# A change to a kernel

A Trainium2 kernel in raw Bass for eight cores. Each change is traced through the code before it is run; then its result is given, and at the end why.

## The inputs

From the reference program:

~~~python
kernel_name = 'mk_seq_preln_d1_jaxref_2048_a7bc33'
def setup_inputs(seed: int = 0):
    np.random.seed(seed)
    _w = jnp.asarray
    def _L0_attn_setup():
        import jax, jax.numpy as jnp
        import numpy as np
        import math
        B, T, D = (2, 2048, 2048)
        H, G, DQ, DV = (16, 4, 128, 128)
        REP = H // G
        ROPE_THETA = 10000.0
        def _rope(x):
            t = x.shape[2]
            inv_freq = 1.0 / ROPE_THETA ** (jnp.arange(0, DQ, 2, dtype=jnp.float32) / DQ)
            freqs = jnp.arange(t, dtype=jnp.float32)[:, None] * inv_freq[None, :]
            freqs = jnp.repeat(freqs, 2, axis=-1)
            cos, sin = (jnp.cos(freqs), jnp.sin(freqs))
            x2 = x.reshape(*x.shape[:-1], DQ // 2, 2)
            rot = jnp.stack([-x2[..., 1], x2[..., 0]], axis=-1).reshape(x.shape)
            return x * cos + rot * sin
        def _alibi(t):
            slopes = 2.0 ** (-jnp.arange(1, H + 1, dtype=jnp.float32) * 8.0 / H)
            pos = jnp.arange(t, dtype=jnp.float32)
            diff = jnp.abs(pos[:, None] - pos[None, :])
            return -diff[None, :, :] * slopes[:, None, None]
        key = jax.random.key(seed)
        ks = jax.random.split(key, 5)
        s = 0.02
        return {'hidden_states': jax.random.normal(ks[0], (B, T, D), jnp.float32), 'Wq': jax.random.normal(ks[1], (D, H * DQ), jnp.float32) * s, 'Wk': jax.random.normal(ks[2], (D, G * DQ), jnp.float32) * s, 'Wv': jax.random.normal(ks[3], (D, G * DV), jnp.float32) * s, 'Wo': jax.random.normal(ks[4], (H * DV, D), jnp.float32) * s, 'bo': jnp.zeros((D,), jnp.float32)}
    _L0_attn_in = _L0_attn_setup()
    def _L0_ffn_setup():
        import jax, jax.numpy as jnp
        import numpy as np
        GROUP_SIZE = 64
        def ternary_quant(w_fp32, g=GROUP_SIZE):
            w = w_fp32.astype(jnp.bfloat16)
            w_g = w.reshape(-1, g)
            scale = jnp.clip(jnp.mean(jnp.abs(w_g), axis=-1, keepdims=True), 1e-08, None)
            q = jnp.clip(jnp.round(w_g / scale), -1, 1)
            w_hat = (q * scale).reshape(w.shape)
            return w + jax.lax.stop_gradient(w_hat - w)
        def rms_norm(x):
            eps = jnp.finfo(x.dtype).eps.astype(jnp.float32)
            xf = x.astype(jnp.float32)
            inv = jax.lax.rsqrt(jnp.mean(xf * xf, axis=-1, keepdims=True) + eps)
            return (xf * inv).astype(x.dtype)
        key = jax.random.key(seed)
        k1, k2, k3 = jax.random.split(key, 3)
        B, S, D = (2, 2048, 2048)
        H = 4 * D
        x = jax.random.normal(k1, (B, S, D), dtype=jnp.float32).astype(jnp.bfloat16)
        w_gate_up = jax.random.normal(k2, (2 * H, D), dtype=jnp.float32) * 0.02
        w_proj = jax.random.normal(k3, (D, H), dtype=jnp.float32) * 0.02
        return {'x': x, 'w_gate_up': w_gate_up, 'w_proj': w_proj}
    _L0_ffn_in = _L0_ffn_setup()
    _d = {
        "L0_attn_hidden_states": _L0_attn_in["hidden_states"],
        "L0_attn_Wq": _L0_attn_in["Wq"],
        "L0_attn_Wk": _L0_attn_in["Wk"],
        "L0_attn_Wv": _L0_attn_in["Wv"],
        "L0_attn_Wo": _L0_attn_in["Wo"],
        "L0_attn_bo": _L0_attn_in["bo"],
        "L0_ffn_w_gate_up": _L0_ffn_in["w_gate_up"],
        "L0_ffn_w_proj": _L0_ffn_in["w_proj"],
    }
    _x0 = _d["L0_attn_hidden_states"]
    _d["L0_attn_hidden_states"] = jax.random.normal(jax.random.fold_in(jax.random.key(seed), 1), (2, 4096, 2048), dtype=_x0.dtype)
    del _x0
    return _d
~~~

## The kernel

This version passes the check below. Parts that the changes do not touch are left out, as marked.

~~~python
import numpy as np
import ml_dtypes
from contextlib import ExitStack
import concourse.bass as bass
import concourse.mybir as mybir
F32 = mybir.dt.float32
BF16 = mybir.dt.bfloat16
AF = mybir.ActivationFunctionType
ALU = mybir.AluOpType
AX = mybir.AxisListType
BF = ml_dtypes.bfloat16
SOFTCAP = 30.0
ROPE_THETA = 10000.0
LN_EPS = 1e-5
RMS_EPS = float(np.finfo(np.float32).eps)
SCALE_MIN = float(np.float32(BF(1e-8)))
T, D, H, G, HFF = 4096, 2048, 16, 4, 8192
DC = D // 128
NT, NCH = T // 128, T // 512
ORDER = (2, 0, 3, 4, 1, 5, 6, 7)
NSTEP = 144
NSLOT = 8
OWN = 128 * NSLOT
GW = G * 128
REP = H // G
# ... lines 26 to 28 left out
NBLK = NB1 + DC * 4
BASE = 16512
KB = 1024
CS = 1.0 / (SOFTCAP * float(np.sqrt(128.0)))
SLOPES = [float(np.float32(2.0) ** np.float32(-(h + 1) * 8.0 / H)) for h in range(H)]
def tiles_of(lane):
    return [lane + 4 * k for k in range(8)] + [t for t in range(NT) if t % 4 != lane]
def quad(b):
    return (b, 8 + 3 * b, 9 + 3 * b, 10 + 3 * b)
def wo_dc(n):
    return n if n < DC else 2 * DC - 1 - n
def wo_slot(n):
    return n % 6 if n < DC else (wo_slot(2 * DC - 1 - n) if n < DC + 6 else wo_slot(n - 6))
def wo_loaded(n):
    return n < DC or n >= DC + 6
def wo_count(n):
    return sum(1 for k in range(n + 1) if wo_loaded(k) and wo_slot(k) == wo_slot(n))
GROUPS = ([(blk, tc) for tc in range(2) for blk in range(4)]
          + [(blk, tc) for blk in range(4, NB1) for tc in range(2)])
def done(blk):
    if blk < 4:
        return 5 + blk
    return 2 * blk + 2 if blk < NB1 else 2 * NB1 + blk - NB1 + 1
def gate_count(blk, tc):
    return blk + 1 + tc if blk >= 4 else 2 * tc + blk // 2 + 1
def up_count(blk, tc):
    return blk + tc if blk >= 5 else 2 * tc + blk // 2 + 1
def chunk_items(ci, kinds):
    return [(kind, ci, i) for kind in kinds for i in range(4)]
ITEMS = (chunk_items(0, "TK") + chunk_items(1, "TK") + chunk_items(0, "V") + chunk_items(1, "V")
         + [("Q", 1, h) for h in range(H)] + chunk_items(2, "TKV") + chunk_items(3, "TKV")
         + chunk_items(4, "TKV") + [("Q", 4, h) for h in range(H)]
         + chunk_items(5, "TKV") + chunk_items(6, "TKV") + chunk_items(7, "TKV"))
NPRE = 28
NFRONT = 4
SHARE = [4, 4, 4, 12]
for n_items, n_steps in ((12, 7), (40, 28), (12, 20), (12, 24)):
    SHARE += [n_items * (i + 1) // n_steps - n_items * i // n_steps for i in range(n_steps)]
SHARE += [0] * (NSTEP - len(SHARE))
STEPS = [(k, g, b) for k in range(NSLOT) for g in range(G) for b in range(k + 1)]
WFIRST = 176
WBESIDE = 14
def wo_quarter(w):
    i = w - WFIRST
    return divmod(i // 2, 4) if i >= 0 and i % 2 == 0 and i // 2 < 4 * WBESIDE else None
def place(item):
    return ITEMS.index(item)
def ended(item):
    return sum(1 for it in ITEMS[:place(item) + 1] if it[0] != "T")
def roped(item):
    return sum(1 for it in ITEMS[:place(item)] if it[0] in "KQ")
def valued(item):
    return sum(1 for it in ITEMS[:place(item)] if it[0] == "V")
def queried(item):
    return sum(1 for it in ITEMS[:place(item)] if it[0] == "Q")
def first_bank(item):
    return sum(2 if it[0] == "T" else 1 for it in ITEMS[:place(item)])
BANK_USE = [(it, j) for it in ITEMS for j in range(2 if it[0] == "T" else 1)]
def step_items(n):
    first = NPRE + sum(SHARE[:n])
    return ITEMS[first:first + SHARE[n]]
def diagonals(w):
    return sum(1 for v in range(w + 1) if STEPS[v // 2][0] == STEPS[v // 2][2])
def half_items(w):
    items = step_items(w // 2)
    cut = (len(items) + 1) // 2
    return items[cut:] if w % 2 else items[:cut]
def last_rotation(ci):
    return ("Q", ci, H - 1) if ci in (1, 4) else ("K", ci, 3)
def bf16_parts(v):
    v = np.asarray(v, dtype=np.float32)
    hi = v.astype(BF)
    r = v - hi.astype(np.float32)
    mid = r.astype(BF)
    return [hi, mid, (r - mid.astype(np.float32)).astype(BF)]
def x_slot(n):
    return n % 4 if n < 8 else n % 2
def x_count(n):
    return sum(1 for m in range(n + 1) if x_slot(m) == x_slot(n))
def x_before(n):
    return max([m for m in range(n) if x_slot(m) == x_slot(n)], default=-1)
def host_inputs(ins):
# ... lines 111 to 115 left out
    wv = np.asarray(ins["Wv"], dtype=np.float32).reshape(DC, 128, GW)
    wvt = np.ascontiguousarray(wv.transpose(1, 0, 2)).reshape(128, DC * GW)
    wq = np.asarray(ins["Wq"], dtype=np.float32).reshape(DC, 128, H, 128)[:, :, :, split]
# ... lines 119 to 130 left out
    for r, part in enumerate(bf16_parts(slope)):
        biasq[:, r], biasq[:, 3 + r] = part[:, None], part[:, None]
    for r, part in enumerate(bf16_parts(-slope[:, None] * p[None, :].astype(np.float32))):
# ... lines 134 to 136 left out
    for c in range(8):
# ... lines 138 to 141 left out
        xs = x[b][order, :]
        ang = order.astype(np.float64)[None, :] * inv[:, None]
        cos_fm = np.concatenate([np.cos(ang), np.cos(ang)]).astype(np.float32)
        sin_fm = np.concatenate([np.sin(ang), -np.sin(ang)]).astype(np.float32)
        near = np.array([tiles[t] - tiles[0] for t in quad(0)])
        dist = (128 * near[None, :, None] + p[:, None, None] - p[None, None, :]).reshape(128, 512)
        biask = np.zeros((4, 32, 8, 128), dtype=BF)
        biask[:, 0:3] = (128 * near[:, None] - 512 * np.arange(8)[None, :]).astype(BF)[:, None, :, None]
        biask[:, 3:6] = p.astype(BF)
        biask[:, 6:9] = 1.0
        biask = biask.reshape(128, 1024)
        in_maps.append(dict(
            x_all=xs, wq=wqt, wk=wkt, wv=wvt,
            wo=wot, bo_fm=bo_fm, wt=wt,
            cos_fm=cos_fm, sin_fm=sin_fm,
            ident=np.eye(128, dtype=BF), ones_sq=np.ones((128, 128), dtype=BF),
            blk4=np.kron(np.eye(32, dtype=np.float32), np.ones((4, 4), dtype=np.float32)).astype(BF),
            x_ofm=np.ascontiguousarray(
                xs[:OWN, :].T.reshape(128, DC, OWN).transpose(1, 0, 2)).reshape(D, OWN),
            biask=biask, biasq=biasq, causal=(dist <= 0).astype(BF),
        ))
    return in_maps
def assemble(results):
    out = np.empty((2, T, D), dtype=np.float32)
    for c in range(8):
        b, lane = c // 4, c % 4
        qall = (np.array(tiles_of(lane)[:NSLOT])[:, None] * 128 + np.arange(128)[None, :]).reshape(-1)
        out[b, qall, :] = results[c]["out_fm"].reshape(DC, 128, OWN).transpose(2, 1, 0).reshape(OWN, D)
    return out
SEMS = ("const wk0 wk1 wk2 wk3 wv atab tab xt0 xt1 xt2 xt3 wq0 wq1 wq2 bns bna half vareps rstd lnout ltp levac proj rope vevac "
        "qk tanh expo mask pv cevac dcopy recip ctx "
        "wo0 wo1 wo2 wo3 wo4 wo5 xin0 xin1 xin2 xin3 womm wores x1copy x1sq x1stat s2small s2rs ln2 x1store "
        "raw0 raw1 raw2 raw3 wpart wtot wsc wabs wsgn wmask wmul wq grp gate up sq sqmm "
        "r2small r2ln r2rs x1ld0 x1ld1 oscale oadd out0 out1").split()
def unit_stats(u):
    if u < 8:
        return (2 * u, 2 * u + 1)
    return (2 * u - 2, 2 * u - 1) if u >= 9 else ()
class Prog:
    pass
def build():
    nc = bass.Bass("TRN2", target_bir_lowering=False)
    P = Prog()
    P.nc = nc
    top = ExitStack()
    EI, EO = "ExternalInput", "ExternalOutput"
    ap = {}
    for n_, sh, dt_, kd in [
        ("x_all", [T, D], F32, EI),
        ("wq", [H * 128, DC * 128], F32, EI), ("wk", [G * 128, D], F32, EI),
        ("wv", [128, DC * GW], F32, EI), ("wo", [H * 128, D], F32, EI),
        ("bo_fm", [128, DC], F32, EI),
        ("wt", [NBLK * 128, 2048], F32, EI), ("x_ofm", [D, OWN], F32, EI),
        ("cos_fm", [128, T], F32, EI), ("sin_fm", [128, T], F32, EI),
        ("ident", [128, 128], BF16, EI), ("ones_sq", [128, 128], BF16, EI), ("blk4", [128, 128], BF16, EI),
        ("biask", [128, 1024], BF16, EI), ("biasq", [128, H * 128], BF16, EI), ("causal", [128, 512], BF16, EI),
        ("out_fm", [D, OWN], F32, EO),
        ("x1s", [D, OWN], F32, "Internal"),
    ]:
        ap[n_] = nc.dram_tensor(n_, sh, dt_, kind=kd).ap()
    P.ap = ap
    P.s = {s: top.enter_context(nc.semaphore(s)) for s in SEMS}
    P.pq = top.enter_context(nc.psum_tensor("pq4", [128, 2048], F32))
    P.p4 = top.enter_context(nc.psum_tensor("pf4t", [128, 512], F32))
    P.p5 = top.enter_context(nc.psum_tensor("pf5t", [128, 512], F32))
    P.p6 = top.enter_context(nc.psum_tensor("pf6t", [128, 512], F32))
    P.p7 = top.enter_context(nc.psum_tensor("pf7t", [128, 512], F32))
    b = {}
    P.b = b
    def at(off, name, shape, dtype):
        b[name] = nc.alloc_sbuf_tensor_at(name, shape, dtype, offset=BASE + off)
        size = shape[1] * (4 if dtype == F32 else 2)
        end = off + (size + 31) // 32 * 32
        assert BASE + end <= 229344, name
        return end
# ... lines 217 to 238 left out
    for n_ in ("cos", "sin"):
# ... lines 240 to 258 left out
    for n_ in ("smm", "smv", "smr", "tmpw0"):
# ... lines 260 to 268 left out
    for i in (0, 1):
        o = at(o, f"wpart{i}", [128, 128], F32)
    for i in range(4):
        o = at(o, f"wsc{i}", [128, 128], BF16)
        o = at(o, f"wth{i}", [128, 128], BF16)
    for i in (0, 1):
        o = at(o, f"sq{i}", [128, OWN], BF16)
    o = at(o, "ln2x", [128, DC * OWN], BF16)
    for i in range(4):
        o = at(o, f"raw{i}", [128, 2048], BF16)
    for i in range(4):
        o = at(o, f"aw{i}", [128, 2048], BF16)
    o = at(o, "hn", [128, NH2 * OWN], BF16)
    o = at(9 * KB, "rbc", [128, OWN], F32)
    for i in (0, 1):
        o = at(o, f"x1l{i}", [128, OWN], F32)
        o = at(o, f"obuf{i}", [128, 512], F32)
    block = top.enter_context(nc.Block())
    block.tensor(lambda e: pe_program(e, P))
    block.scalar(lambda e: act_program(e, P))
    block.vector(lambda e: dve_program(e, P))
    block.gpsimd(lambda e: pool_program(e, P))
    block.sync(lambda e: sp_program(e, P))
    top.close()
    return nc
def pf(P, i, tw=512):
    if i < 4:
        return P.pq[:, i * 512: i * 512 + tw]
    return (P.p4, P.p5, P.p6, P.p7)[i - 4][:, 0:tw]
def own(P, name, dc, tc):
    return P.b[name][:, dc * OWN + tc * 512: dc * OWN + tc * 512 + 512]
def x1_tile(P, dc, tc):
    o = tc * 512 * DC + dc * 512
    return P.b["x1"][:, o:o + 512]
def key_tile(P, g, st):
    o = (st // 4) * 2048 + g * 512 + (st % 4) * 128
    return P.b["kfm"][:, o:o + 128]
def value_tile(P, st):
    o = (7 - st // 4) * 2048 + (st % 4) * 512
    return P.b["vtm"][:, o:o + 512]
def q_cols(P, k, g):
    o = k * 2048 + g * 512
    return P.b["qctx"][:, o:o + 512]
def ctx_half(P, hc, tc):
    return P.b["qctx"][:, tc * 8192:(tc + 1) * 8192].rearrange("p (k f) -> p k f", f=2048)[:, :, hc * 128:hc * 128 + 128]
def lnfm(P, ci):
    return P.b["lnfm1" if ci == 0 else "lnfm0"]
def probs(P, w, i):
    return P.b[f"pr{w % 4}"][:, i * 512:(i + 1) * 512]
def chunk(P, k, c):
    return P.b[f"aw{k % 4}"][:, c * 128:(c + 1) * 128]
def sum_bank(P, k):
    return pf(P, (6 if k < 4 else 4) + k % 2)
def pe_program(e, P):
    s, b, pq = P.s, P.b, P.pq
    ident, ones = b["ident_sb"], b["ones_sq_sb"]
    e.wait_ge(s["const"], 64)
    def wait_bank(u):
        if u >= 2:
            (kind, ci, i), j = BANK_USE[u - 2]
            if kind == "T":
                e.wait_ge(s["levac"], 2 * (4 * ci + i) + j + 1)
            elif kind == "V":
                e.wait_ge(s["vevac"], valued((kind, ci, i)) + 1)
            else:
                e.wait_ge(s["rope"], 4 * roped((kind, ci, i)) + 3)
    def project(item):
        kind, ci, i = item
        u = first_bank(item)
        ln = lnfm(P, ci)
        if kind == "T":
            n = 4 * ci + i
            e.wait_ge(s["lnout"], n + 1)
            for j in range(2):
                wait_bank(u + j)
                tp = pf(P, 6 + (u + j) % 2).bitcast(BF16)
                for c in range(8):
                    m = e.transpose(tp[:, c * 128:(c + 1) * 128],
                                    b[f"ln1tm{n % 2}"][:, (8 * j + c) * 128:(8 * j + c + 1) * 128], ident[:])
                m.then_inc(s["ltp"], 1)
            return
        bank = pf(P, 6 + u % 2)
        wait_bank(u)
        if kind == "Q":
            n = queried(item)
            e.wait_ge(s[f"wq{n % 3}"], 16 * (n // 3 + 1))
            for dc in range(DC):
                m = e.matmul(bank, b[f"wqh{n % 3}"][:, dc * 128:(dc + 1) * 128], ln[:, dc * 512:(dc + 1) * 512],
                             start=(dc == 0), stop=(dc == DC - 1))
        elif kind == "K":
            if i == 0:
                e.wait_ge(s["levac"], 8 * ci + 8)
            if ci == 0:
                e.wait_ge(s[f"wk{i}"], 16)
            for dc in range(DC):
                m = e.matmul(bank, b["wkb"][:, i * D + dc * 128: i * D + dc * 128 + 128],
                             ln[:, dc * 512:(dc + 1) * 512], start=(dc == 0), stop=(dc == DC - 1))
        else:
            if ci == 0 and i == 0:
                e.wait_ge(s["wv"], 16)
            for dc in range(DC):
                m = e.matmul(bank, ln[:, dc * 512 + i * 128: dc * 512 + i * 128 + 128],
                             b["wvb"][:, dc * GW:(dc + 1) * GW], start=(dc == 0), stop=(dc == DC - 1))
        m.then_inc(s["proj"], 1)
# ... lines 373 to 387 left out
    def scores(w):
# ... lines 389 to 394 left out
        for j in range(2):
            r = 32 * (2 * half + j)
            e.matmul(pf(P, 2 * half + j), b["biask_sb"][r:r + 32, (k - bq) * 128:(k - bq + 1) * 128],
                     b["biasq_sb"][r:r + 32, g * 512:(g + 1) * 512], start=True, stop=False)
        e.wait_ge(s["rope"], 4 * roped(("Q", 4 if k >= 4 else 1, 4 * g + 3)) + 4)
        last = max(ORDER.index(st // 4) for st in quad(bq))
        e.wait_ge(s["rope"], 4 * roped(("K", last, g)) + 4)
# ... lines 402 to 424 left out
    for item in ITEMS[:NPRE]:
# ... lines 426 to 445 left out
    e.wait_ge(s["ctx"], 32)
    def block_sum(k):
        e.wait_ge(s["wabs"], k + 1)
        if k == 4:
            e.wait_ge(s["s2small"], 6)
        if k >= 2:
            e.wait_ge(s["wsc"], 2 * (k - 2) + 1)
        for c in range(4):
            m = e.matmul(sum_bank(P, k), b["blk4_sb"][:], b[f"aw{k % 4}"][:, c * 512:(c + 1) * 512],
                         start=(c == 0), stop=(c == 3))
        m.then_inc(s["wtot"], 1)
    def ln2_stat(n):
        dc = n % DC
        e.wait_ge(s["x1copy"], n + 1)
        if n == DC:
            e.wait_ge(s["s2small"], 2)
        e.matmul(pf(P, 4), b["ones_sq_sb"][:], b[f"x1b{n % 2}"][:], start=(dc == 0), stop=(dc == DC - 1))
        e.wait_ge(s["x1sq"], n + 1)
        e.matmul(pf(P, 5), b["ones_sq_sb"][:], b[f"x1q{n % 2}"][:], start=(dc == 0), stop=(dc == DC - 1)
                 ).then_inc(s["x1stat"], 1)
    for n in range(DC, 2 * DC):
# ... lines 467 to 481 left out
    def square_sum(hc):
        e.wait_ge(s["sq"], hc + 1)
        if hc == 0:
            e.wait_ge(s["wsc"], 8)
        for tc in range(2):
            m = e.matmul(pf(P, 6 + tc), b["ones_sq_sb"][:], b[f"sq{hc % 2}"][:, tc * 512: tc * 512 + 512],
                         start=(hc == 0), stop=(hc == NH2 - 1))
        m.then_inc(s["sqmm"], 1)
    for g, (blk, tc) in enumerate(GROUPS):
        if tc == 0 or blk < 4:
            e.wait_ge(s["wq"], blk + 1)
        if g < 4:
            e.wait_ge(s["wores"], 29 + g)
        else:
            pb, pt = GROUPS[g - 4]
            if pb % 2:
                e.wait_ge(s["up"], up_count(pb, pt))
            else:
                e.wait_ge(s["gate"], gate_count(pb, pt))
        for c in range(DC):
            if g == 0 or g == 4:
                e.wait_ge(s["ln2"], 32 * tc + 2 * c + 2)
            m = e.matmul(pf(P, g % 4), chunk(P, blk, c), own(P, "ln2x", c, tc), start=(c == 0), stop=(c == DC - 1))
            if c == (12 if blk < 4 else 4) and tc == 1 and blk >= 1:
                block_sum(blk + 3)
            if c == 8:
                if g == 0:
                    ln2_stat(30)
                    ln2_stat(31)
                if blk >= 4 and blk % 2 == 0 and tc == 0:
                    square_sum(blk // 2 - 2)
        m.then_inc(s["grp"], 1)
    for k in range(NB1, NBLK):
        db, sb = divmod(k - NB1, 4)
        e.wait_ge(s["wq"], k + 1)
        if sb == 0:
            if db == 0:
                e.wait_ge(s["gate"], gate_count(NB1 - 2, 1))
            elif db == 1:
                e.wait_ge(s["up"], up_count(NB1 - 1, 1))
            else:
                e.wait_ge(s["oscale"], 2 * (db - 1))
        for c in range(16):
            hc = 16 * sb + c
            for tc in range(2):
                if db == 0 and c == 15:
                    e.wait_ge(s["up"], up_count(2 * hc + 1, tc))
                m = e.matmul(pf(P, 2 * (db % 2) + tc), chunk(P, k, c), own(P, "hn", hc, tc),
                             start=(hc == 0), stop=(hc == NH2 - 1))
            if c == 7 and k in (NB1, NB1 + 2):
                square_sum(k // 2 - 2)
            if c == 10 and k + 3 < NBLK:
                block_sum(k + 3)
        m.then_inc(s["grp"], 1)
def act_program(e, P):
    s, b = P.s, P.b
    def project(item):
        kind, ci, i = item
        u = first_bank(item)
        if kind == "T":
            n = 4 * ci + i
            if i == 0 and ci >= 2:
                e.wait_ge(s["proj"], ended(item))
            for j in range(2):
                e.wait_ge(s["ltp"], 2 * n + j + 1)
                e.copy(out=lnfm(P, ci)[:].rearrange("p (dc n) -> p dc n", n=512)
                       [:, 8 * j:8 * j + 8, i * 128:(i + 1) * 128],
                       in_=pf(P, 6 + (u + j) % 2).bitcast(BF16).rearrange("p (k n) -> p k n", n=128)
                       ).then_inc(s["levac"], 1)
        elif kind == "V":
            e.wait_ge(s["proj"], ended(item))
            e.activation(out=value_tile(P, 4 * ORDER[ci] + i), in_=pf(P, 6 + u % 2), func=AF.Copy
                         ).then_inc(s["vevac"], 1)
    def leave(n):
        k, g, bq = STEPS[n]
        e.wait_ge(s["pv"], 2 * n + 2)
        e.activation(out=q_cols(P, k, g), in_=P.p4[:], func=AF.Copy).then_inc(s["cevac"], 1)
        if n >= 1:
            e.wait_ge(s["ctx"], 4 * k + g)
        e.activation(out=b["dsb"][:], in_=P.p5[:], func=AF.Copy).then_inc(s["dcopy"], 1)
    for item in ITEMS[:NPRE]:
        project(item)
    def expo(w):
        e.wait_ge(s["tanh"], w + 1)
        if w >= 4:
            e.wait_ge(s["pv"], w - 3)
        e.activation(out=b[f"pr{w % 4}"][:], in_=b[f"u{w % 2}"][:], func=AF.Exp, scale=SOFTCAP).then_inc(s["expo"], 1)
# ... lines 569 to 593 left out
    def weight_parts(k):
        e.wait_ge(s[f"raw{k % 4}"], 16 * (k // 4 + 1))
        if k >= 4:
            e.wait_ge(s["grp"], done(k - 4))
        e.activation(out=b[f"aw{k % 4}"][:], in_=b[f"raw{k % 4}"][:], func=AF.Abs).then_inc(s["wabs"], 1)
        e.wait_ge(s["wabs"], k + 1)
        e.activation(out=b[f"raw{k % 4}"][:], in_=b[f"raw{k % 4}"][:], func=AF.Sign).then_inc(s["wsgn"], 1)
    def half_rstd(tc):
        e.wait_ge(s["s2small"], 4 * tc + 4)
        e.activation(out=b["smr"][:], in_=b["smv"][:], func=AF.Ln).then_inc(s["s2rs"], 1)
        e.wait_ge(s["s2rs"], 2 * tc + 1)
        e.activation(out=b["smr"][:], in_=b["smr"][:], func=AF.Exp, scale=-0.5).then_inc(s["s2rs"], 1)
    def square(hc):
        e.wait_ge(s["up"], up_count(2 * hc + 1, 1))
        if hc >= 2:
            e.wait_ge(s["sqmm"], hc - 1)
        e.activation(out=b[f"sq{hc % 2}"][:], in_=b["hn"][:, hc * OWN:(hc + 1) * OWN], func=AF.Square
                     ).then_inc(s["sq"], 1)
    def residual_parts(n):
        x1 = x1_tile(P, wo_dc(n), n // DC)
        e.wait_ge(s["wores"], n + 1)
        if n >= 2:
            e.wait_ge(s["x1stat"], n - 1)
        e.activation(out=b[f"x1b{n % 2}"][:], in_=x1, func=AF.Copy).then_inc(s["x1copy"], 1)
        e.activation(out=b[f"x1q{n % 2}"][:], in_=x1, func=AF.Square).then_inc(s["x1sq"], 1)
# ... lines 619 to 628 left out
    for g, (blk, tc) in enumerate(GROUPS):
        if blk % 2 == 0:
            hc = blk // 2
            e.wait_ge(s["grp"], g + 1)
            if hc == 12 and tc == 0:
                e.wait_ge(s["ln2"], 4 * DC)
                e.wait_ge(s["x1store"], 32 * DC)
            e.activation(out=own(P, "hn", hc, tc), in_=pf(P, g % 4), func=AF.Silu).then_inc(s["gate"], 1)
        if tc == 1:
            weight_parts(blk + 4)
            if blk % 2 == 0 and blk >= 2:
                square(blk // 2 - 1)
    for k in range(NB1, NBLK):
        if k == NB1 + 3:
            for tc in range(2):
# ... lines 644 to 647 left out
                e.activation(out=rb, in_=rb, func=AF.Exp, scale=-0.5).then_inc(s["r2rs"], 1)
        if k + 4 < NBLK:
            weight_parts(k + 4)
        if k == NB1:
            square(k // 2 - 1)
def dve_program(e, P):
    s, b = P.s, P.b
    def group_scales(k):
        e.wait_ge(s["wtot"], k + 1)
        e.reduce_sum(b[f"wpart{k % 2}"][:].unsqueeze(2), sum_bank(P, k).rearrange("p (c j) -> p j c", c=4), axis=AX.X
                     ).then_inc(s["wpart"], 1)
        e.wait_ge(s["wpart"], k + 1)
        e.tensor_scalar(b[f"wsc{k % 4}"][:], b[f"wpart{k % 2}"][:], 1.0 / 64, SCALE_MIN, ALU.mult, ALU.max
                        ).then_inc(s["wsc"], 1)
        e.wait_ge(s["wsc"], 2 * k + 1)
        e.tensor_scalar(b[f"wth{k % 4}"][:], b[f"wsc{k % 4}"][:], 0.5, None, ALU.mult).then_inc(s["wsc"], 1)
    def ternary(k):
        a3 = b[f"aw{k % 4}"][:].rearrange("p (c j) -> p c j", c=16)
        e.wait_ge(s["wsc"], 2 * k + 2)
        e.wait_ge(s["wabs"], k + 1)
        e.tensor_tensor(a3, a3, b[f"wth{k % 4}"][:].unsqueeze(1).broadcast_to([128, 16, 128]), ALU.is_gt
                        ).then_inc(s["wmask"], 1)
        e.wait_ge(s["wmask"], k + 1)
        e.tensor_tensor(a3, a3, b[f"wsc{k % 4}"][:].unsqueeze(1).broadcast_to([128, 16, 128]), ALU.mult
                        ).then_inc(s["wmul"], 1)
        e.wait_ge(s["wmul"], k + 1)
        e.wait_ge(s["wsgn"], k + 1)
        e.tensor_mul(b[f"aw{k % 4}"][:], b[f"aw{k % 4}"][:], b[f"raw{k % 4}"][:]).then_inc(s["wq"], 1)
    def x_stats(n):
        x, st, mv = b[f"xt{x_slot(n)}"], b[f"bst{n % 2}"], b[f"mv{n % 4}"]
        e.wait_ge(s[f"xt{x_slot(n)}"], 16 * x_count(n))
        if n >= 2:
            e.wait_ge(s["bna"], n - 1)
        if n >= 4:
            e.wait_ge(s["lnout"], n - 3)
        for c in range(4):
            e.bn_stats(st[:, 6 * c:6 * c + 6], x[:, 512 * c:512 * c + 512]).then_inc(s["bns"], 1)
        e.wait_ge(s["bns"], 4 * n + 4)
        e.bn_aggr(mv[:], st[:]).then_inc(s["bna"], 1)
    def x_normal(n):
        e.wait_ge(s["rstd"], n + 1)
        if n >= 2:
            e.wait_ge(s["ltp"], 2 * (n - 2) + 2)
        e.tensor_scalar(b[f"ln1tm{n % 2}"][:], b[f"xt{x_slot(n)}"][:], b[f"mv{n % 4}"][:, 0:1], b[f"rs{n % 4}"][:],
                        ALU.subtract, ALU.mult).then_inc(s["lnout"], 1)
    def project(item):
        kind, ci, i = item
        if kind == "T":
            n = 4 * ci + i
            if n + 2 < NT:
                x_normal(n + 2)
            if n + 3 < NT:
                x_stats(n + 3)
            return
        if kind == "V":
            return
        r = roped(item)
        c = ORDER[ci]
        cos, sin = b["cos"], b["sin"]
        ps = pf(P, 6 + first_bank(item) % 2)
        if kind == "K" and i == 0:
            e.wait_ge(s["tab"], 32 * (ci + 1))
        e.wait_ge(s["proj"], ended(item))
        if r:
            e.wait_ge(s["rope"], 4 * r)
        e.tensor_tensor(b["rt1"][:], ps, cos[:], ALU.mult).then_inc(s["rope"], 1)
        e.tensor_tensor(b["rt2"][0:64, :], ps[64:128, :], sin[64:128, :], ALU.mult).then_inc(s["rope"], 1)
        e.tensor_tensor(b["rt2"][64:128, :], ps[0:64, :], sin[0:64, :], ALU.mult).then_inc(s["rope"], 1)
        e.wait_ge(s["rope"], 4 * r + 3)
        if kind == "K":
            o = c * 2048 + i * 512
            e.tensor_tensor(b["kfm"][:, o:o + 512], b["rt1"][:], b["rt2"][:], ALU.add).then_inc(s["rope"], 1)
        else:
            q4 = (b["qctx"][:, c * 8192:(c + 1) * 8192].rearrange("p (k f) -> p k f", f=2048)
                  [:, :, i * 128:(i + 1) * 128])
            e.tensor_tensor(q4, b["rt1"][:].rearrange("p (k n) -> p k n", n=128),
                            b["rt2"][:].rearrange("p (k n) -> p k n", n=128), ALU.add).then_inc(s["rope"], 1)
    def masked(w):
        pr = b[f"pr{w % 4}"][:].rearrange("p (t h q) -> p t h q", t=2, h=4)
        ca = b["causal_sb"][:, w % 2 * 256: w % 2 * 256 + 256].rearrange("p (t q) -> p t q", t=2)
        e.wait_ge(s["expo"], w + 1)
        e.tensor_tensor(pr, pr, ca.unsqueeze(2).broadcast_to([128, 2, 4, 128]), ALU.mult).then_inc(s["mask"], 1)
    def divide(n):
        k, g, bq = STEPS[n]
        e.wait_ge(s["dcopy"], 4 * k + g + 1)
        e.reciprocal(b["dsb"][:], b["dsb"][:]).then_inc(s["recip"], 1)
        e.wait_ge(s["recip"], 4 * k + g + 1)
        e.tensor_tensor(q_cols(P, k, g), q_cols(P, k, g), b["dsb"][:], ALU.mult).then_inc(s["ctx"], 1)
    def residual(n):
        dc, tc = wo_dc(n), n // DC
        if n % 4 == 0:
            e.wait_ge(s[f"xin{dc // 4}"], 16 * (tc + 1))
        e.wait_ge(s["womm"], n + 1)
        x1 = x1_tile(P, dc, tc)
        bank = pf(P, n % 4) if tc else pf(P, 6 + (len(BANK_USE) + n) % 2)
        e.scalar_tensor_tensor(x1, bank, b["bo_fm_sb"][:, dc:dc + 1], x1, ALU.add, ALU.add).then_inc(s["wores"], 1)
    x_stats(0)
    x_normal(0)
    x_stats(1)
    x_normal(1)
    x_stats(2)
    for item in ITEMS[:NPRE]:
        project(item)
    e.wait_ge(s["atab"], 48)
    for n in range(NSTEP):
        k, g, bq = STEPS[n]
        if n < NFRONT:
            if n >= 2:
                divide(n - 2)
            for item in step_items(n):
                project(item)
        for w in (2 * n, 2 * n + 1):
            if n >= NFRONT:
                for item in half_items(w):
                    project(item)
            if bq == k:
                masked(w)
            if wo_quarter(w) and wo_quarter(w)[1] == 3:
                residual(wo_quarter(w)[0])
        if n >= NFRONT and STEPS[n - 1][2] == 0:
# ... lines 768 to 771 left out
    def half_moments(tc):
        k = 4 * tc
        e.wait_ge(s["x1stat"], DC * (tc + 1))
        if tc:
            e.wait_ge(s["ln2"], 2 * DC)
        e.tensor_scalar(b["smm"][:], pf(P, 4), 1.0 / D, None, ALU.mult).then_inc(s["s2small"], 1)
        e.tensor_scalar(b["smv"][:], pf(P, 5), 1.0 / D, LN_EPS, ALU.mult, ALU.add).then_inc(s["s2small"], 1)
        e.wait_ge(s["s2small"], k + 1)
        e.tensor_mul(b["smr"][:], b["smm"][:], b["smm"][:]).then_inc(s["s2small"], 1)
        e.wait_ge(s["s2small"], k + 3)
        e.tensor_sub(b["smv"][:], b["smv"][:], b["smr"][:]).then_inc(s["s2small"], 1)
    def normalize(tc, dc):
        i = DC * tc + dc
        e.wait_ge(s["s2rs"], 2 * tc + 2)
        if i >= 2:
            e.wait_ge(s["ln2"], 2 * i - 2)
        e.tensor_tensor(b[f"tmpw{i % 2}"][:], x1_tile(P, dc, tc), b["smm"][:], ALU.subtract).then_inc(s["ln2"], 1)
        e.wait_ge(s["ln2"], 2 * i + 1)
        e.tensor_tensor(own(P, "ln2x", dc, tc), b[f"tmpw{i % 2}"][:], b["smr"][:], ALU.mult).then_inc(s["ln2"], 1)
    for u in range(DC):
        residual(DC + u)
# ... lines 793 to 804 left out
    for dc in range(DC):
        normalize(1, dc)
    def gated(blk, tc):
        h = own(P, "hn", blk // 2, tc)
        g = GROUPS.index((blk, tc))
        e.wait_ge(s["grp"], g + 1)
        e.wait_ge(s["gate"], gate_count(blk - 1, tc))
        e.tensor_mul(h, h, pf(P, g % 4)).then_inc(s["up"], 1)
    gated(1, 0)
    gated(3, 0)
    gated(1, 1)
    for k in range(4, NBLK + 4):
        if k < NBLK:
            group_scales(k)
            ternary(k)
        if k == 5:
            gated(3, 1)
        if 8 <= k < NB1 + 3 and k % 2 == 0:
            gated(k - 3, 0)
            gated(k - 3, 1)
        if k == NB1 + 5:
            e.wait_ge(s["sqmm"], NH2)
            e.wait_ge(s["grp"], done(NB1 - 1))
            for tc in range(2):
                e.tensor_scalar(b["rbc"][:, tc * 512: tc * 512 + 512], pf(P, 6 + tc), 1.0 / HFF, RMS_EPS,
                                ALU.mult, ALU.add).then_inc(s["r2small"], 1)
        if k >= NB1 + 6 and (k - NB1 - 6) % 4 == 0:
            db = (k - NB1 - 6) // 4
            for tc in range(2):
                n = 2 * db + tc
                ob = b[f"obuf{n % 2}"]
                e.wait_ge(s["grp"], done(NB1 + 4 * db + 3))
                e.wait_ge(s["r2rs"], tc + 1)
                if n >= 2:
                    e.wait_ge(s[f"out{n % 2}"], 16 * (n // 2))
                e.tensor_tensor(ob[:], pf(P, 2 * (db % 2) + tc), b["rbc"][:, tc * 512: tc * 512 + 512], ALU.mult
                                ).then_inc(s["oscale"], 1)
                e.wait_ge(s[f"x1ld{db % 2}"], 16 * (db // 2 + 1))
                e.wait_ge(s["oscale"], n + 1)
                e.tensor_add(ob[:], ob[:], b[f"x1l{db % 2}"][:, tc * 512: tc * 512 + 512]).then_inc(s["oadd"], 1)
def pool_program(e, P):
    s, b, ap = P.s, P.b, P.ap
    def load_wq(n):
        h = n % H
        if n >= 3:
            e.wait_ge(s["proj"], ended([it for it in ITEMS if it[0] == "Q"][n - 3]))
        e.dma_start(out=b[f"wqh{n % 3}"][:], in_=ap["wq"][h * 128:(h + 1) * 128, :]).then_inc(s[f"wq{n % 3}"], 16)
    def x_rstd(n):
        e.wait_ge(s["bna"], n + 1)
        if n >= 4:
            e.wait_ge(s["lnout"], n - 3)
        e.tensor_scalar(b[f"rs{n % 4}"][:], b[f"mv{n % 4}"][:, 1:2], LN_EPS, None, ALU.add).then_inc(s["vareps"], 1)
        e.wait_ge(s["vareps"], n + 1)
        e.tensor_tensor(b[f"rs{n % 4}"][:], b[f"rs{n % 4}"][:], b["mhalf"][:], ALU.pow).then_inc(s["rstd"], 1)
    e.memset(b["mhalf"][:], -0.5).then_inc(s["half"], 1)
    e.wait_ge(s["half"], 1)
    def load_wk(g):
        e.dma_start(out=b["wkb"][:, g * D:(g + 1) * D], in_=ap["wk"][g * 128:(g + 1) * 128, :]
                    ).then_inc(s[f"wk{g}"], 16)
    x_rstd(0)
    x_rstd(1)
    load_wk(0)
    load_wk(1)
    x_rstd(2)
    load_wk(2)
    load_wk(3)
    for item in ITEMS:
        kind, ci, i = item
        if kind == "T" and 4 * ci + i + 3 < NT:
            x_rstd(4 * ci + i + 3)
            if ci == 0 and i == 1:
                e.dma_start(out=b["wvb"][:], in_=ap["wv"]).then_inc(s["wv"], 16)
            if ci == 0 and i >= 1:
                load_wq(i - 1)
        if kind == "Q" and 1 <= queried(item) < 2 * H - 2:
            load_wq(queried(item) + 2)
    def load_wo(n):
        if n >= 6:
            e.wait_ge(s["womm"], n - 5)
        dc = wo_dc(n)
        e.dma_start(out=b[f"wob{wo_slot(n)}"][:], in_=ap["wo"][dc * 128:(dc + 1) * 128, :]
                    ).then_inc(s[f"wo{wo_slot(n)}"], 16)
    def load_block(k):
        if k >= 4:
            e.wait_ge(s["wq"], k - 3)
        e.dma_start(out=b[f"raw{k % 4}"][:], in_=ap["wt"][k * 128:(k + 1) * 128, :]).then_inc(s[f"raw{k % 4}"], 16)
    e.wait_ge(s["proj"], ended(ITEMS[-1]))
    for n in range(DC):
        load_wo(n)
    e.wait_ge(s["ctx"], 32)
    for k in range(3):
        load_block(k)
    for n in range(DC + 6, 2 * DC):
        load_wo(n)
        if n == DC + 6:
            load_block(3)
        if n in (24, 26, 29, 31):
            load_block({24: 4, 26: 5, 29: 6, 31: 7}[n])
    for k in range(8, NBLK):
        load_block(k)
def sp_program(e, P):
    s, b, ap = P.s, P.b, P.ap
    def load_x(n):
        if x_before(n) >= 0:
            e.wait_ge(s["lnout"], x_before(n) + 1)
        o = 512 * ORDER[n // 4] + 128 * (n % 4)
        e.dma_start(out=b[f"xt{x_slot(n)}"][:], in_=ap["x_all"][o:o + 128, :]).then_inc(s[f"xt{x_slot(n)}"], 16)
    def load_tables(ci):
        c = ORDER[ci]
        if ci:
            e.wait_ge(s["rope"], 4 * roped(last_rotation(ci - 1)) + 4)
        for n_ in ("cos", "sin"):
            e.dma_start(out=b[n_][:], in_=ap[n_ + "_fm"][:, c * 512:(c + 1) * 512]).then_inc(s["tab"], 16)
    for n in range(4):
        load_x(n)
    for src, dst in [("ident", "ident_sb"), ("blk4", "blk4_sb"), ("ones_sq", "ones_sq_sb"), ("bo_fm", "bo_fm_sb")]:
        e.dma_start(out=b[dst][:], in_=ap[src]).then_inc(s["const"], 16)
    load_tables(0)
    e.wait_ge(s["wk2"], 16)
    for n in range(4, 8):
        load_x(n)
    for src in ("biask", "biasq", "causal"):
        e.dma_start(out=b[src + "_sb"][:], in_=ap[src]).then_inc(s["atab"], 16)
    load_tables(1)
    for n in range(8, NT):
        load_x(n)
        if n % 4 == 3:
            load_tables(n // 4)
    def store_out(db, tc):
        n = 2 * db + tc
        e.wait_ge(s["oadd"], n + 1)
        e.dma_start(out=ap["out_fm"][db * 128:(db + 1) * 128, tc * 512: tc * 512 + 512], in_=b[f"obuf{n % 2}"][:]
                    ).then_inc(s[f"out{n % 2}"], 16)
    def load_residual(i, tc):
        o = tc * 512 * DC + i * 2048
        e.dma_start(out=b["x1"][:, o:o + 2048].rearrange("p (dc n) -> p dc n", n=512),
                    in_=ap["x_ofm"][512 * i:512 * i + 512, tc * 512:tc * 512 + 512].rearrange("(dc p) n -> p dc n", p=128)
                    ).then_inc(s[f"xin{i}"], 16)
    def store_residual(n):
        dc, tc = wo_dc(n), n // DC
        e.wait_ge(s["wores"], n + 1)
        e.dma_start(out=ap["x1s"][dc * 128:(dc + 1) * 128, tc * 512: tc * 512 + 512], in_=x1_tile(P, dc, tc)
                    ).then_inc(s["x1store"], 16)
    e.wait_ge(s["proj"], ended(ITEMS[-1]))
    for i in range(4):
        load_residual(i, 0)
    for n in range(WBESIDE - 1):
        store_residual(n)
    e.wait_ge(s["ctx"], 32)
    for i in (3, 2, 1, 0):
        load_residual(i, 1)
    for n in range(WBESIDE - 1, 2 * DC):
        store_residual(n)
    e.wait_ge(s["x1store"], 32 * DC)
    e.wait_ge(s["grp"], done(NB1 - 1))
    for db in range(DC):
        if db >= 2:
            e.wait_ge(s["oadd"], 2 * (db - 1))
        e.dma_start(out=b[f"x1l{db % 2}"][:], in_=ap["x1s"][db * 128:(db + 1) * 128, :]
                    ).then_inc(s[f"x1ld{db % 2}"], 16)
        if db >= 1:
            for tc in range(2):
                store_out(db - 1, tc)
# ... lines 968 to 986 left out
    res = run_bass_kernel_spmd(nc, in_maps, core_ids=list(range(8)))
    return assemble(res.results)
~~~

## The check

Each version is built for the chip and then run in the instruction-level simulator with its race detector on. The run must end, and the outputs must be finite and agree with the reference within bounds. A version can fail by a data race, a semaphore race, a deadlock, NaN or inf, wrong values, a read of memory that it has not written, or a refusal by the build. The simulator fills memory that was never written with NaN and refuses most reads of bytes that still belong to an earlier tile.

## Change 1, to the kernel above

~~~diff
--- before.py
+++ after.py
@@ -55,13 +55,13 @@
     return blk + tc if blk >= 5 else 2 * tc + blk // 2 + 1
 def chunk_items(ci, kinds):
     return [(kind, ci, i) for kind in kinds for i in range(4)]
-ITEMS = (chunk_items(0, "TK") + chunk_items(1, "TK") + chunk_items(0, "V") + chunk_items(1, "V")
+ITEMS = (chunk_items(0, "TKV") + chunk_items(1, "TKV")
          + [("Q", 1, h) for h in range(H)] + chunk_items(2, "TKV") + chunk_items(3, "TKV")
          + chunk_items(4, "TKV") + [("Q", 4, h) for h in range(H)]
          + chunk_items(5, "TKV") + chunk_items(6, "TKV") + chunk_items(7, "TKV"))
-NPRE = 28
+NPRE = 32
 NFRONT = 4
-SHARE = [4, 4, 4, 12]
+SHARE = [4, 4, 6, 6]
 for n_items, n_steps in ((12, 7), (40, 28), (12, 20), (12, 24)):
     SHARE += [n_items * (i + 1) // n_steps - n_items * i // n_steps for i in range(n_steps)]
 SHARE += [0] * (NSTEP - len(SHARE))
@@ -156,6 +156,8 @@
             cos_fm=cos_fm, sin_fm=sin_fm,
             ident=np.eye(128, dtype=BF), ones_sq=np.ones((128, 128), dtype=BF),
             blk4=np.kron(np.eye(32, dtype=np.float32), np.ones((4, 4), dtype=np.float32)).astype(BF),
+            blk32=np.kron(np.eye(32, dtype=np.float32), np.ones((4, 1), dtype=np.float32)).astype(BF),
+            spread=np.tile(np.kron(np.eye(32, dtype=np.float32), np.ones((1, 4), dtype=np.float32)), (4, 1)).astype(BF),
             x_ofm=np.ascontiguousarray(
                 xs[:OWN, :].T.reshape(128, DC, OWN).transpose(1, 0, 2)).reshape(D, OWN),
             biask=biask, biasq=biasq, causal=(dist <= 0).astype(BF),
@@ -171,7 +173,7 @@
 SEMS = ("const wk0 wk1 wk2 wk3 wv atab tab xt0 xt1 xt2 xt3 wq0 wq1 wq2 bns bna half vareps rstd lnout ltp levac proj rope vevac "
         "qk tanh expo mask pv cevac dcopy recip ctx "
         "wo0 wo1 wo2 wo3 wo4 wo5 xin0 xin1 xin2 xin3 womm wores x1copy x1sq x1stat s2small s2rs ln2 x1store "
-        "raw0 raw1 raw2 raw3 wpart wtot wsc wabs wsgn wmask wmul wq grp gate up sq sqmm "
+        "raw0 raw1 raw2 raw3 sumc wsl wsplit wpart wtot wsc wabs wsgn wmask wmul wq grp gate up sq sqmm "
         "r2small r2ln r2rs x1ld0 x1ld1 oscale oadd out0 out1").split()
 def unit_stats(u):
     if u < 8:
@@ -194,6 +196,7 @@
         ("wt", [NBLK * 128, 2048], F32, EI), ("x_ofm", [D, OWN], F32, EI),
         ("cos_fm", [128, T], F32, EI), ("sin_fm", [128, T], F32, EI),
         ("ident", [128, 128], BF16, EI), ("ones_sq", [128, 128], BF16, EI), ("blk4", [128, 128], BF16, EI),
+        ("blk32", [128, 32], BF16, EI), ("spread", [128, 128], BF16, EI),
         ("biask", [128, 1024], BF16, EI), ("biasq", [128, H * 128], BF16, EI), ("causal", [128, 512], BF16, EI),
         ("out_fm", [D, OWN], F32, EO),
         ("x1s", [D, OWN], F32, "Internal"),
@@ -279,6 +282,11 @@
     for i in range(4):
         o = at(o, f"aw{i}", [128, 2048], BF16)
     o = at(o, "hn", [128, NH2 * OWN], BF16)
+    for i in (0, 1):
+        o = at(o, f"wsp{i}", [128, 384], BF16)
+    o = at(o, "wres", [128, 128], F32)
+    o = at(o, "blk32_sb", [128, 32], BF16)
+    o = at(o, "spread_sb", [128, 128], BF16)
     o = at(9 * KB, "rbc", [128, OWN], F32)
     for i in (0, 1):
         o = at(o, f"x1l{i}", [128, OWN], F32)
@@ -454,6 +462,27 @@
             m = e.matmul(sum_bank(P, k), b["blk4_sb"][:], b[f"aw{k % 4}"][:, c * 512:(c + 1) * 512],
                          start=(c == 0), stop=(c == 3))
         m.then_inc(s["wtot"], 1)
+    def slice_sum(k):
+        e.wait_ge(s["wabs"], k + 1)
+        if k == 4:
+            e.wait_ge(s["s2small"], 6)
+            e.wait_ge(s["sumc"], 32)
+        else:
+            e.wait_ge(s["wpart"], k)
+        for i in range(4):
+            m = e.matmul(P.p4[32 * i:32 * i + 32, :], b["blk32_sb"][:], b[f"aw{k % 4}"][:, i * 512:(i + 1) * 512],
+                         start=True, stop=True)
+        m.then_inc(s["wsl"], 1)
+    def spread_sum(k):
+        e.wait_ge(s["wsplit"], 4 * (k - 4) + 4)
+        if k == 4:
+            e.wait_ge(s["s2small"], 6)
+        if k >= 6:
+            e.wait_ge(s["wsc"], 2 * (k - 2) + 1)
+        for c in range(3):
+            m = e.matmul(P.p5[:, k % 2 * 128:k % 2 * 128 + 128], b["spread_sb"][:], b[f"wsp{k % 2}"][:, c * 128:(c + 1) * 128],
+                         start=(c == 0), stop=(c == 2))
+        m.then_inc(s["wtot"], 1)
     def ln2_stat(n):
         dc = n % DC
         e.wait_ge(s["x1copy"], n + 1)
@@ -502,8 +531,11 @@
             if g == 0 or g == 4:
                 e.wait_ge(s["ln2"], 32 * tc + 2 * c + 2)
             m = e.matmul(pf(P, g % 4), chunk(P, blk, c), own(P, "ln2x", c, tc), start=(c == 0), stop=(c == DC - 1))
-            if c == (12 if blk < 4 else 4) and tc == 1 and blk >= 1:
-                block_sum(blk + 3)
+            if tc == 1:
+                if c == (6 if blk >= 4 else 13) and blk >= 2:
+                    spread_sum(blk + 2)
+                if c == (1 if blk >= 4 else 11) and blk >= 1:
+                    slice_sum(blk + 3)
             if c == 8:
                 if g == 0:
                     ln2_stat(30)
@@ -530,8 +562,10 @@
                              start=(hc == 0), stop=(hc == NH2 - 1))
             if c == 7 and k in (NB1, NB1 + 2):
                 square_sum(k // 2 - 2)
-            if c == 10 and k + 3 < NBLK:
-                block_sum(k + 3)
+            if c == 8 and k + 3 < NBLK:
+                slice_sum(k + 3)
+            if c == 11 and k + 2 < NBLK:
+                spread_sum(k + 2)
         m.then_inc(s["grp"], 1)
 def act_program(e, P):
     s, b = P.s, P.b
@@ -654,13 +688,23 @@
     s, b = P.s, P.b
     def group_scales(k):
         e.wait_ge(s["wtot"], k + 1)
-        e.reduce_sum(b[f"wpart{k % 2}"][:].unsqueeze(2), sum_bank(P, k).rearrange("p (c j) -> p j c", c=4), axis=AX.X
-                     ).then_inc(s["wpart"], 1)
-        e.wait_ge(s["wpart"], k + 1)
-        e.tensor_scalar(b[f"wsc{k % 4}"][:], b[f"wpart{k % 2}"][:], 1.0 / 64, SCALE_MIN, ALU.mult, ALU.max
+        if k < 4:
+            total = b[f"wpart{k % 2}"][:]
+            e.reduce_sum(total.unsqueeze(2), sum_bank(P, k).rearrange("p (c j) -> p j c", c=4), axis=AX.X
+                         ).then_inc(s["wpart"], 1)
+            e.wait_ge(s["wpart"], k + 1)
+        else:
+            total = P.p5[:, k % 2 * 128:k % 2 * 128 + 128]
+        e.tensor_scalar(b[f"wsc{k % 4}"][:], total, 1.0 / 64, SCALE_MIN, ALU.mult, ALU.max
                         ).then_inc(s["wsc"], 1)
         e.wait_ge(s["wsc"], 2 * k + 1)
         e.tensor_scalar(b[f"wth{k % 4}"][:], b[f"wsc{k % 4}"][:], 0.5, None, ALU.mult).then_inc(s["wsc"], 1)
+    def quarter_sums(k):
+        e.wait_ge(s["wsl"], k - 3)
+        if k >= 6:
+            e.wait_ge(s["wsplit"], 4 * (k - 6) + 4)
+        e.reduce_sum(b[f"wpart{k % 2}"][:].unsqueeze(2), P.p4[:].rearrange("p (c j) -> p j c", c=4), axis=AX.X
+                     ).then_inc(s["wpart"], 1)
     def ternary(k):
         a3 = b[f"aw{k % 4}"][:].rearrange("p (c j) -> p c j", c=16)
         e.wait_ge(s["wsc"], 2 * k + 2)
@@ -694,6 +738,8 @@
         kind, ci, i = item
         if kind == "T":
             n = 4 * ci + i
+            if n == 8:
+                x_stats(10)
             if n + 2 < NT:
                 x_normal(n + 2)
             if n + 3 < NT:
@@ -741,13 +787,20 @@
         x1 = x1_tile(P, dc, tc)
         bank = pf(P, n % 4) if tc else pf(P, 6 + (len(BANK_USE) + n) % 2)
         e.scalar_tensor_tensor(x1, bank, b["bo_fm_sb"][:, dc:dc + 1], x1, ALU.add, ALU.add).then_inc(s["wores"], 1)
-    x_stats(0)
-    x_normal(0)
-    x_stats(1)
-    x_normal(1)
-    x_stats(2)
+    for ci in range(2):
+        x_stats(4 * ci)
+        for n in range(4 * ci + 1, 4 * ci + 4):
+            x_stats(n)
+            x_normal(n - 1)
+        x_normal(4 * ci + 3)
+        for i in range(4):
+            project(("K", ci, i))
+    for n in (8, 9):
+        x_stats(n)
+        x_normal(n)
     for item in ITEMS[:NPRE]:
-        project(item)
+        if item[0] == "Q":
+            project(item)
     e.wait_ge(s["atab"], 48)
     for n in range(NSTEP):
         k, g, bq = STEPS[n]
@@ -813,15 +866,18 @@
     gated(1, 0)
     gated(3, 0)
     gated(1, 1)
+    quarter_sums(4)
     for k in range(4, NBLK + 4):
-        if k < NBLK:
-            group_scales(k)
-            ternary(k)
-        if k == 5:
+        if k == 6:
             gated(3, 1)
         if 8 <= k < NB1 + 3 and k % 2 == 0:
             gated(k - 3, 0)
             gated(k - 3, 1)
+        if k + 1 < NBLK:
+            quarter_sums(k + 1)
+        if k < NBLK:
+            group_scales(k)
+            ternary(k)
         if k == NB1 + 5:
             e.wait_ge(s["sqmm"], NH2)
             e.wait_ge(s["grp"], done(NB1 - 1))
@@ -862,20 +918,28 @@
         e.dma_start(out=b["wkb"][:, g * D:(g + 1) * D], in_=ap["wk"][g * 128:(g + 1) * 128, :]
                     ).then_inc(s[f"wk{g}"], 16)
     x_rstd(0)
-    x_rstd(1)
     load_wk(0)
     load_wk(1)
-    x_rstd(2)
+    x_rstd(1)
     load_wk(2)
     load_wk(3)
+    x_rstd(2)
+    e.dma_start(out=b["wvb"][:], in_=ap["wv"]).then_inc(s["wv"], 16)
+    for n in range(3, 6):
+        x_rstd(n)
+    load_wq(0)
+    x_rstd(6)
+    load_wq(1)
+    x_rstd(7)
+    load_wq(2)
+    x_rstd(8)
+    x_rstd(9)
     for item in ITEMS:
         kind, ci, i = item
-        if kind == "T" and 4 * ci + i + 3 < NT:
+        if kind == "T" and 8 <= 4 * ci + i < NT - 3:
+            if 4 * ci + i == 8:
+                x_rstd(10)
             x_rstd(4 * ci + i + 3)
-            if ci == 0 and i == 1:
-                e.dma_start(out=b["wvb"][:], in_=ap["wv"]).then_inc(s["wv"], 16)
-            if ci == 0 and i >= 1:
-                load_wq(i - 1)
         if kind == "Q" and 1 <= queried(item) < 2 * H - 2:
             load_wq(queried(item) + 2)
     def load_wo(n):
@@ -900,8 +964,27 @@
             load_block(3)
         if n in (24, 26, 29, 31):
             load_block({24: 4, 26: 5, 29: 6, 31: 7}[n])
-    for k in range(8, NBLK):
-        load_block(k)
+    def split_sums(k):
+        n = 4 * (k - 4)
+        part, res, sp = b[f"wpart{k % 2}"], b["wres"], b[f"wsp{k % 2}"]
+        e.wait_ge(s["wpart"], k + 1)
+        if n:
+            e.wait_ge(s["wsplit"], n)
+        if k >= 6:
+            e.wait_ge(s["wtot"], k - 1)
+        e.tensor_scalar(sp[:, 0:128], part[:], 1.0, None, ALU.mult).then_inc(s["wsplit"], 1)
+        e.wait_ge(s["wsplit"], n + 1)
+        e.tensor_tensor(res[:], part[:], sp[:, 0:128], ALU.subtract).then_inc(s["wsplit"], 1)
+        e.wait_ge(s["wsplit"], n + 2)
+        e.tensor_scalar(sp[:, 128:256], res[:], 1.0, None, ALU.mult).then_inc(s["wsplit"], 1)
+        e.wait_ge(s["wsplit"], n + 3)
+        e.tensor_tensor(sp[:, 256:384], res[:], sp[:, 128:256], ALU.subtract).then_inc(s["wsplit"], 1)
+    split_sums(4)
+    split_sums(5)
+    for k in range(8, NBLK + 2):
+        if k < NBLK:
+            load_block(k)
+        split_sums(k - 2)
 def sp_program(e, P):
     s, b, ap = P.s, P.b, P.ap
     def load_x(n):
@@ -920,7 +1003,7 @@
     for src, dst in [("ident", "ident_sb"), ("blk4", "blk4_sb"), ("ones_sq", "ones_sq_sb"), ("bo_fm", "bo_fm_sb")]:
         e.dma_start(out=b[dst][:], in_=ap[src]).then_inc(s["const"], 16)
     load_tables(0)
-    e.wait_ge(s["wk2"], 16)
+    e.wait_ge(s["wv"], 16)
     for n in range(4, 8):
         load_x(n)
     for src in ("biask", "biasq", "causal"):
@@ -955,6 +1038,9 @@
         load_residual(i, 1)
     for n in range(WBESIDE - 1, 2 * DC):
         store_residual(n)
+    e.wait_ge(s["ln2"], 4 * DC)
+    for n_ in ("blk32", "spread"):
+        e.dma_start(out=b[n_ + "_sb"][:], in_=ap[n_]).then_inc(s["sumc"], 16)
     e.wait_ge(s["x1store"], 32 * DC)
     e.wait_ge(s["grp"], done(NB1 - 1))
     for db in range(DC):
~~~

### Trace

1. Hunks in order.
- `ITEMS`, `NPRE` 28→32, `SHARE`: chunk order becomes T0 K0 V0 T1 K1 V1, with eight Q heads before the steps.
- `blk32` [128,32] and `spread` [128,128]: two new bf16 inputs.
- `SEMS`: `sumc`, `wsl`, `wsplit`.
- SBUF after `hn`: `wsp0/1`, `wres`, `blk32_sb`, `spread_sb`.
- PE: `block_sum(k)` for k>=4 becomes `slice_sum` (bank p4) plus `spread_sum` (bank p5, columns `k%2*128`).
- DVE: `quarter_sums`; `group_scales` reads p5 for k>=4; new order of layer-norm work; `gated(3,1)` at k=6.
- Pool: new order of `x_rstd`, `wv`, `load_wq`; new `split_sums`.
- SP: waits `wv` instead of `wk2`; loads the two new tables after `ln2` 64.

2. Are the shares complete? 24 chunk items plus 8 Q are 32; 4+4+6+6 brings 52, as 28+24 did. Steps 0 and 1 hold Q8–15, step 2 holds T8–T11, K, K, and step 3 K, K and four V. The total agrees.

3. Does the front deadlock? DVE runs `x_stats(0)`, `x_stats(1)`, `x_normal(0)` and so on to `x_normal(3)`, then K0. Pool's `x_rstd(1)` needs `bna` 2, and `x_rstd(4)` needs `bna` 5 and `lnout` 1. The `wv` load follows `x_rstd(2)` (`bna` 3), before x4 is needed, so SP's `e.wait_ge(s["wv"], 16)` is met. `x_normal(2)` needs `ltp` 2, from T0. V0 waits `wv`; ACT runs T0, V0, T1 in item order, so T4's bank wait on `vevac` is met.

4. Middle trip: `x_normal(8)` needs `ltp` 14 and `x_normal(9)` 16, T7. `load_x(10)` waits `lnout` 9. At T8 DVE runs `x_stats(10)`, `x_normal(10)`, `x_stats(11)`; Pool runs `x_rstd(10)`, `x_rstd(11)`. At n=28 Pool reaches `x_rstd(31)`. Each tile is handled once, and the order of K and Q rotations still agrees with `roped`.

5. Is the new sum right? `slice_sum` gives p4 row 32i+m, the sum of four partitions for slice i. Reducing over c gives `wpart[32i+m, j]`. `spread` has ones from row 32i+m to columns 4m..4m+3, so the four slices add to the old total. Three bf16 parts carry the fp32 value. Each of the four M=32 outputs has its own quadrant; the Trainium skill's PSUM page says `first_mm` clears only the quadrants written and lets different column tiles share a bank. Operands are SBUF bf16 and fp32 PSUM, and Pool touches SBUF only. This closes.

6. First trips of the weight pipeline. `slice_sum(4)` at g=5, c=11 waits `wabs` 5, `s2small` 6 (the last p4/p5 moment reads) and `sumc` 32. DVE's `quarter_sums(4)` waits `wsl` 1 and raises `wpart` from 4 to 5. At g=6, `slice_sum(5)` waits `wpart` 5, and `spread_sum(4)` waits `wsplit` 4. `wtot` becomes 5, which `group_scales(4)` waits for. At g=7, slice 6 waits `wpart` 6 and spread 5 waits `wsplit` 8. No cycle appears.

7. Middle and last trips. At g=9, spread 6 waits `wsplit` 12; Pool's `split_sums(6)` follows `load_block(8)`, needing `wq` 5, which `ternary(4)` gave. At g=11 `up` 4 comes from `gated(3,1)` at the head of DVE's k=6. At k=NB1, slice NB1+3 waits `wpart` NB1+3, given in DVE's iteration NB1+1. The bounds `k+3<NBLK` and `k+2<NBLK` end both streams at NBLK-1, as do `quarter_sums` and Pool's loop. No deadlock is found.

8. Buffers. `quarter_sums(k)` overwrites `wpart[k%2]` after `wsplit` 4(k-6)+4, the end of split k-2. `split_sums(k)` overwrites `wsp[k%2]` after `wtot` k-1, spread k-2. `wres` is guarded by `wsplit` n. p4 is rewritten only after `wpart` k, its previous read. These close. The bytes behind `hn` and their earlier owners depend on omitted lines of `build`; `sumc` waits `ln2` 64, and nothing more is decided there.

9. Is p5 guarded by bank? `spread_sum(k)` writes `P.p5[:, k % 2 * 128:k % 2 * 128 + 128]` on all four quadrants. `group_scales(k-1)` reads the other 128 columns of that same bank through `total`. The guard is `e.wait_ge(s["wsc"], 2 * (k - 2) + 1)`, which covers only the read for k-2; for k=5 there is none. The old `sum_bank` alternated whole banks, so a k-2 guard sufficed there.

10. Does another edge order spread 5 after the read for 4? Spread 5 needs `wsplit` 8, hence `wpart` 6, hence `quarter_sums(5)`. DVE issues `quarter_sums(k + 1)` before `group_scales(k)`, so that edge precedes the read. PE at g=7 also has `wq` 4 and, through slice 6, `wpart` 6 and `wabs` 7; none follows `group_scales(4)`.

11. Middle trip, spread 9 at blk 7, tc 1: `wq` 8 gives `group_scales(7)`; `load_block(11)` before `split_sums(9)` needs `wq` 8, again 7; slice 10 needs `quarter_sums(9)`, which precedes `group_scales(8)`; `up` for (5,1) comes at the head of k=8, also earlier. The read of spread 8 is unordered against the write of spread 9. In the down phase, `wq` k+1 covers k while spread k+2 meets the read for k+1. The gap repeats in the down phase.

12. Is disjointness of columns enough? The PSUM page says a TensorE write and a VectorE read of one bank and quadrant collide even at disjoint columns, and that guarding must be by bank and quadrant. So the suspicion stands. In time, spread 5 comes nearly a group of matmuls after spread 4, so actual overlap is only possible; the missing order is certain.

13. Forecast: arithmetic, front order and semaphore counts hold. The one fault is the p5 bank, written by PE for block k while DVE may still read block k-1, first at k=5. A detector judging order by bank reports it; one judging by bytes or actual overlap would let it by. A data race is the likelier result.

Verdict before the run: it fails with a data race (chance of passing: 42 in 100).

### Result

The version failed with a data race.

~~~text
PsumBankConflict: PSUM bank conflict (core 0): PE WRITE(pf5t) and the earlier DVE READ(pf5t) both use PSUM bank 5, partitions 0-31, and nothing orders them: the earlier instruction is DVE instruction #710 and engine PE is only synchronized with DVE instructions through #709.
Prior Instruction I-20869 : DVE TensorScalarPtr out=[dt.bfloat16@wsc0_106_set:[[128, 128], [1, 128]]] in=[dt.float32@pf5t_set:[[512, 128], [1, 128]], 0.015625, 0.000000010011717677116394] op0=AluOpType.mult reverse0=False op1=AluOpType.max reverse1=False apply_transpose=False is_tensor_scalar_addr=False is_scalar_tensor_tensor=False is_tensor_tensor_scan=False negate_second_output=False  update:S[wsc]++1
Current Instruction I-7154 :  PE Matmult out=[dt.float32@pf5t_set+128:[[512, 128], [1, 128]]] in=[dt.bfloat16@wsp1_127_set:[[384, 128], [1, 128]], dt.bfloat16@spread_sb_130_set:[[128, 128], [1, 128]]] start_tensor_calc=True stop_tensor_calc=False tile_size=(128, 128) tile_position=(0, 0) 
~~~

## Trying a fix

Steps 9 to 11 found this. PE's WRITE of pf5t+128 is `spread_sum(5)`; DVE instruction #710, writing wsc0, is `group_scales(4)`; PE is ordered only through #709. `spread_sum(k)` needs the count of `group_scales(k-1)`, because no printed bank is free for alternation.

~~~diff
--- before.py
+++ after.py
@@ -478,6 +478,6 @@
         if k == 4:
             e.wait_ge(s["s2small"], 6)
-        if k >= 6:
-            e.wait_ge(s["wsc"], 2 * (k - 2) + 1)
+        if k >= 5:
+            e.wait_ge(s["wsc"], 2 * (k - 1) + 1)
         for c in range(3):
             m = e.matmul(P.p5[:, k % 2 * 128:k % 2 * 128 + 128], b["spread_sb"][:], b[f"wsp{k % 2}"][:, c * 128:(c + 1) * 128],
~~~

`wsc` 2(k-1)+1 comes from the read of the previous block's totals, so every later write to p5 follows it. The new risk is a cycle: that read needs `spread_sum(k-1)` and `quarter_sums(k)`, whose slice PE issues earlier, and gated work only on finished groups, so none appears. Slices in p4 already wait for the previous read. A fault later in the run, or in the left-out layout behind `hn`, could still show. Chance of passing: 87 in 100.

The patched version passed the check.

The run confirms that the new wait closes the missing order on bank 5 and that no deadlock, wrong value or second fault shows in the simulator; the patched version was not run on a chip. The patch cures the fault and keeps all of the change. It gives up only the freedom of `spread_sum(k)` to start before `group_scales(k-1)` has read its totals. The printed lines show another place, which was not run: with `quarter_sums(k + 1)` after `group_scales(k)` on DVE, the `wsplit` count that `spread_sum(k + 1)` awaits would itself follow the read for k.

## Why change 1 failed

The deciding rule is in the message and on the PSUM page of the Trainium skill: accesses by two engines to one bank and quadrant must be ordered as a whole, whichever columns they touch. In the kernel before the change, `sum_bank` alternated banks 4 and 5 for these blocks, so the same k-2 wait sufficed.

A chip is exposed too: the page reports `PSUM_COLLISION` and wrong reads when such accesses overlap, even at disjoint columns. Whether they overlap in time here was not tested.

The trace in hindsight. Steps 9 and 10 decided it and hold: the k-2 wait leaves the read for k-1 open, and `quarter_sums(5)` comes before `group_scales(4)`.

The result settles the doubt in step 13: the detector judges by bank, since the reported columns are disjoint. The patched version differs from the failing one only in this wait. Its pass bears out, in the simulator, the front order of steps 3 and 4, the sum of step 5 and the pipeline of steps 6 and 7. Step 8 left the bytes behind `hn` open because lines of `build` are left out; the pass settles that for the simulator only.

To carry over. When a double buffer moves from two PSUM banks to two column ranges of one bank, recheck every wait between the matmul that writes and the engine that reads: the guard must cover the latest read of that bank in the quadrants written, whatever its columns, not just the last read of the same columns.
